# A change to a kernel

A Trainium2 kernel in Tile for eight cores. Each change is traced through the code before it is run; then its result is given, and at the end why.

## The inputs

From the reference program:

~~~python
kernel_name = 'mk_adj_preln_d4_adj_r2_9f3f6d'
~~~

The reference program's inputs, by name, type and shape, before any split over the cores:

~~~text
x: bfloat16 [8, 1024, 64]
adj: bfloat16 [1024, 1024]
L0_gnn_H: bfloat16 [1024, 64]
L0_gnn_W: bfloat16 [64, 64]
L0_gnn_W_ind: bfloat16 [64, 64]
L0_gnn_a_node: bfloat16 [64]
L0_gnn_a_gn: bfloat16 [64]
L0_gnn_a_ge: bfloat16 [64]
L0_gnn_fcW: bfloat16 [64, 128]
L0_gnn_fcb: bfloat16 [128]
L0_gnn_av: bfloat16 [128]
L1_gnn_W: bfloat16 [64, 64]
L1_gnn_a: bfloat16 [128]
L2_gnn_net_params: bfloat16 [8192]
L3_gnn_Wh: bfloat16 [8, 64, 128]
L3_gnn_bh: bfloat16 [8, 128]
L3_gnn_W_out: bfloat16 [1024, 64]
L3_gnn_b_out: bfloat16 [64]
~~~

## The kernel

This version passes the check below. Parts that the changes do not touch are left out, as marked.

~~~python
import ml_dtypes
import numpy as np
import concourse.bass as bass
import concourse.tile as tile
from concourse import mybir
from contextlib import ExitStack
F32 = mybir.dt.float32
BF = mybir.dt.bfloat16
I32 = mybir.dt.int32
I16 = mybir.dt.int16
ALU = mybir.AluOpType
ACT = mybir.ActivationFunctionType
AX = mybir.AxisListType
NEG = -1.0e30
K0 = 10
def input_shard_spec():
    return {"x": (("core_a", "core_b", "hbm"), None, None)}
def bc(ap, n):
    return ap.unsqueeze(len(ap.shape)).broadcast_to(list(ap.shape) + [n])
def bmid(ap, n):
    return ap.unsqueeze(1).broadcast_to([ap.shape[0], n, ap.shape[1]])
def exact(tc, ins, c):
    nc = tc.nc
    V, S, G, T, D = nc.vector, nc.scalar, nc.gpsimd, nc.tensor, nc.sync
    xin, X, mine, adjT, idb, idf, wcat, fcb, fcbb = (c[k] for k in ("xin", "X", "mine", "adjT", "idb", "idf", "wcat", "fcb", "fcbb"))
    with ExitStack() as es:
        wp = es.enter_context(tc.sbuf_pool(name="xw", bufs=1))
        w2 = es.enter_context(tc.sbuf_pool(name="xw2", bufs=2))
        pa = es.enter_context(tc.psum_pool(name="xpa", bufs=2))
        pb = es.enter_context(tc.psum_pool(name="xpb", bufs=4))
        def psA(shape, dt=F32):
            return pa.tile(shape, dt, name="xa", tag="a")
        def psB(shape, dt=F32):
            return pb.tile(shape, dt, name="xb", tag="b")
        def sb(shape, dt, name):
            return wp.tile(shape, dt, name="x_" + name)
        def sb2(shape, dt, name):
            return w2.tile(shape, dt, name="x_" + name, tag="x_" + name)
# ... lines 39 to 43 left out
        V.tensor_copy(out=X[:], in_=xin[:])
        def norm():
# ... lines 46 to 48 left out
            xc = sb2([128, 8, 64], F32, "xc")
# ... lines 50 to 110 left out
        hW = sb([128, 8, 64], F32, "hW")
# ... lines 112 to 122 left out
        ps = mm2(wcat[:, 65:66].broadcast_to([64, 64]), hT, 64)
        lg = sb([64, 1024], F32, "lg")
        S.copy(out=lg[:], in_=ps[:])
        V.scalar_tensor_tensor(out=lg[:], in0=lg[:], scalar=0.2, in1=lg[:], op0=ALU.mult, op1=ALU.max)
        mb = sb([64, 1024], F32, "mb")
        V.tensor_tensor(out=lg[:], in0=lg[:], in1=c["mT"], op=ALU.mult)
        V.tensor_scalar(out=mb[:], in0=c["mT"], scalar1=1.0e9, scalar2=-1.0e9, op0=ALU.mult, op1=ALU.add)
        V.tensor_tensor(out=lg[:], in0=lg[:], in1=mb[:], op=ALU.add)
        mx = sb([64, 1], F32, "mx")
        V.reduce_max(out=mx[:], in_=lg[:], axis=AX.X)
        V.tensor_scalar(out=mx[:], in0=mx[:], scalar1=-1.0, scalar2=None, op0=ALU.mult)
        al = sb([64, 1024], BF, "al")
        De = sb([64, 1], F32, "De")
        S.activation(out=al[:], in_=lg[:], func=ACT.Exp, bias=mx[:], accum_out=De[:])
        V.reciprocal(out=De[:], in_=De[:])
        ps = psB([128, 8, 64], BF)
# ... lines 139 to 141 left out
        V.tensor_copy(out=aln[:], in_=ps[:])
        ps = psB([64, 64])
# ... lines 144 to 146 left out
        V.tensor_scalar(out=ha[:, 1, :], in0=ps[:], scalar1=De[:], scalar2=None, op0=ALU.mult)
        aggx = sb([64, 64], BF, "aggx")
        V.tensor_copy(out=aggx[:], in_=ha[:, 1, :])
        he = sb([64, 64], F32, "he")
        elu(ha[:, 0, :], ha[:, 1, :], he[:])
        ps = psB([64, 2, 64])
        for i in range(2):
            T.transpose(ps[:, i, :], ha[:, i, :], idf[:64, :64])
        haT = sb([64, 2, 64], BF, "haT")
        V.tensor_copy(out=haT[:], in_=ps[:])
        ps = psB([128, 64])
        T.matmul(ps[:], lhsT=c["fcW"][:], rhs=haT[:, 0, :], start=True, stop=True)
        th = sb([128, 64], BF, "th")
        S.activation(out=th[:], in_=ps[:], func=ACT.Tanh, bias=fcb[:, 0:1])
        ps = psB([64, 2])
# ... lines 162 to 164 left out
        V.tensor_copy(out=sg[:], in_=ps[:])
        ps = psB([128, 2, 64])
# ... lines 167 to 169 left out
        V.tensor_copy(out=sgb[:], in_=ps[:])
        cf = sb([128, 8, 64], F32, "cf")
        V.tensor_tensor(out=cf[:], in0=c["mk"], in1=bmid(sgb[:, 0, :], 8), op=ALU.mult)
        be = sb([128, 8, 64], F32, "be")
        V.tensor_scalar(out=be[:], in0=c["mk"], scalar1=1.0e9, scalar2=-1.0e9, op0=ALU.mult, op1=ALU.add)
        V.tensor_tensor(out=cf[:], in0=cf[:], in1=be[:], op=ALU.add)
        m8 = sb([128, 8], F32, "m8")
        V.reduce_max(out=m8[:], in_=cf[:], axis=AX.X)
        V.tensor_tensor(out=cf[:], in0=cf[:], in1=bc(m8[:], 64), op=ALU.subtract)
        S.activation(out=cf[:], in_=cf[:], func=ACT.Exp)
        V.reduce_sum(out=m8[:], in_=cf[:], axis=AX.X)
        V.reciprocal(out=m8[:], in_=m8[:])
        V.tensor_tensor(out=cf[:], in0=cf[:], in1=bc(m8[:], 64), op=ALU.mult)
        V.tensor_tensor(out=be[:], in0=bmid(sgb[:, 1, :], 8), in1=bc(gn[:], 64), op=ALU.add)
        S.activation(out=be[:], in_=be[:], func=ACT.Tanh, scale=0.5)
        V.tensor_scalar(out=be[:], in0=be[:], scalar1=0.5, scalar2=0.5, op0=ALU.mult, op1=ALU.add)
# ... lines 186 to 207 left out
        V.tensor_copy(out=pb16[:], in_=pair[:])
# ... lines 209 to 218 left out
        V.tensor_tensor(out=ci[:], in0=s2[:, 0, :], in1=s2[:, 1, :], op=ALU.subtract)
        S.activation(out=ci[:], in_=ci[:], func=ACT.Tanh, scale=0.5)
        V.tensor_scalar(out=ci[:], in0=ci[:], scalar1=0.5, scalar2=0.5, op0=ALU.mult, op1=ALU.add)
        V.tensor_tensor(out=X[:], in0=X[:], in1=pair[:, 1], op=ALU.add)
        df = sb([128, 8, 64], F32, "df")
        V.tensor_tensor(out=df[:], in0=pair[:, 0], in1=pair[:, 1], op=ALU.subtract)
        V.tensor_tensor(out=df[:], in0=df[:], in1=bc(ci[:], 64), op=ALU.mult)
        V.tensor_tensor(out=X[:], in0=X[:], in1=df[:], op=ALU.add)
# ... lines 227 to 234 left out
        ps = mm2(c["w1c"][:, 65:66].broadcast_to([64, 128]), hT)
        e2b = sb([128, 8, 128], F32, "e2b")
        S.copy(out=e2b[:].rearrange("p a b -> p (a b)"), in_=ps[:])
# ... lines 238 to 250 left out
        V.tensor_tensor(out=X[:], in0=X[:], in1=df[:], op=ALU.add)
# ... lines 252 to 268 left out
        V.tensor_copy(out=hT3[:], in_=transp(h)[:])
        h3 = sb([128, 8, 64], BF, "h3")
        V.tensor_copy(out=h3[:], in_=h[:])
# ... lines 272 to 292 left out
        ps = psB([128, 8, 64])
# ... lines 294 to 296 left out
        V.tensor_copy(out=h2[:], in_=ps[:])
        h2T = transp(h2)
        attend(scores(h2T, h2T), h2, o1)
        V.tensor_tensor(out=o1[:], in0=o1[:], in1=bmid(c["bof"][:], 8), op=ALU.add)
        V.scalar_tensor_tensor(out=o1[:], in0=o1[:], scalar=0.01, in1=o1[:], op0=ALU.mult, op1=ALU.max)
        V.tensor_tensor(out=mine[:], in0=X[:], in1=o1[:], op=ALU.add)
def kernel(tc, ins, outs):
    nc = tc.nc
    V, S, G, T, D = nc.vector, nc.scalar, nc.gpsimd, nc.tensor, nc.sync
    out = outs[0]
    with ExitStack() as es:
        cp = es.enter_context(tc.sbuf_pool(name="const", bufs=1))
        esW = es.enter_context(ExitStack())
        wp = esW.enter_context(tc.sbuf_pool(name="work", bufs=1))
        w2 = esW.enter_context(tc.sbuf_pool(name="work2", bufs=2))
# ... lines 312 to 326 left out
        S.dma_start(out=con[:], in_=c1[:, :])
        idb = con[:, 0:128]
        trib = con[:, 128:256]
        con2 = cp.tile([128, 2057], BF, name="con2")
        jdiag = con2[:, 2048:2056]
        idp = con2[:, 0:1024].rearrange("p (a b) -> p a b", a=8)
        sel = con2[:, 1024:2048].rearrange("p (a b) -> p a b", a=8)
        Hn = cp.tile([128, 8, 64], BF, name="Hn")
        w0 = cp.tile([64, 64], BF, name="w0")
        D.dma_start(out=w0[:], in_=ins["L0_gnn_W"][:, :])
        wcat = cp.tile([64, 130], BF, name="wcat")
        avec = cp.tile([64, 3], BF, name="avec")
        for i, k in enumerate(["L0_gnn_a_gn", "L0_gnn_a_node", "L0_gnn_a_ge"]):
            (S if i == 1 else D).dma_start(out=avec[:, i : i + 1], in_=ins[k].rearrange("(p o) -> p o", o=1))
        S.dma_start(out=wcat[:, 66:130], in_=ins["L0_gnn_W_ind"][:, :])
        S.dma_start(out=Hn[:], in_=ins["L0_gnn_H"].rearrange("(p t) e -> p t e", t=8))
# ... lines 343 to 347 left out
        G.dma_start(out=fcW[:], in_=ins["L0_gnn_fcW"][:, :])
        fcbb = cp.tile([128, 2], BF, name="fcbb")
        G.dma_start(out=fcbb[:, 0:1], in_=ins["L0_gnn_fcb"].rearrange("(p o) -> p o", o=1))
        G.dma_start(out=fcbb[:, 1:2], in_=ins["L0_gnn_av"].rearrange("(p o) -> p o", o=1))
# ... lines 352 to 363 left out
        for g2 in range(2):
            D.dma_start(out=wpad[g2 * 64 : (g2 + 1) * 64, g2], in_=ins["L3_gnn_Wh"].rearrange("h c d -> c h d"))
# ... lines 366 to 368 left out
        onesb = cp.tile([128, 128], BF, name="onesb")
        G.memset(onesb[:], 1.0)
        kc5 = cp.tile([128, K0 // 2], F32, name="kc5")
        for g2 in range(2):
            gr = slice(g2 * 64, g2 * 64 + 64)
            for i in range(K0 // 2):
                G.memset(kc5[gr, i : i + 1], float(2 * i + g2 + 1))
# ... lines 376 to 380 left out
        half = cp.tile([128, 1], F32, name="half")
        G.memset(half[:], 0.5)
# ... lines 383 to 385 left out
        G.tensor_copy(out=idf[:], in_=idb)
        nidb = cp.tile([128, 128], BF, name="nidb")
        G.tensor_scalar(out=nidb[:], in0=idb, scalar1=-1.0, scalar2=None, op0=ALU.mult)
        zrow = cp.tile([1, 512], BF, name="zrow")
        G.memset(zrow[:], 0.0)
        X = cp.tile([128, 8, 64], F32, name="X")
        adjn_v = adjn[:].rearrange("p t (m s) -> p t s m", s=8)
        adjT = cp.tile([128, 8, 1024], BF, name="adjT")
        def center(src, dt, st=None):
            if st is None:
# ... lines 396 to 428 stand in the diff
                T.transpose(ps[:, i * 128 : (i + 1) * 128], src[:, hf * 4 + i, :], idb)
            sl = slice(hf * 512, hf * 512 + 512)
            if E is S:
# ... lines 432 to 442 left out
        def psA(shape, dt=F32):
            return pa.tile(shape, dt, name="psa", tag="a")
        def psB(shape, dt=F32):
            return pb.tile(shape, dt, name="psb", tag="b")
        def psG(shape, dt=F32):
            return pg.tile(shape, dt, name="psg", tag="g")
        def psT(shape, dt=F32):
            return pt.tile(shape, dt, name="pst", tag="t")
        def psQ(shape, dt=F32):
            return pq.tile(shape, dt, name="psq_", tag="q")
        def adjT_mm(tm):
            ps = (psT if tm % 2 == 0 else psB)([128, 8, 128], BF)
            for t in range(8):
                T.transpose(ps[:, t, :], adjn_v[:, t, tm, :], idb)
            return ps
        def adjT_ev(tm, ps):
            (S.copy if tm % 2 == 0 else V.tensor_copy)(out=adjT[:, tm, :].rearrange("p (t n) -> p t n", t=8), in_=ps[:])
        ET = mybir.EngineType
# ... lines 461 to 470 stand in the diff
        xc, y, rstd = center(xin, BF)
        transp(psB, xc, 0, hT, S)
        w0T = cp.tile([64, 64], BF, name="w0T")
        V.tensor_copy(out=w0T[:], in_=psw[:])
# ... lines 475 to 501 stand in the diff
        hWf = wp.tile([128, 64, 8], BF, name="hWf")
        gs = cp.tile([128, 8, 2], F32, name="gs")
        sn = wp.tile([128, 8], F32, name="sn")
        hww = wp.tile([128, 8, 65], BF, name="hww")
        tqs = [(slice(0, 3), 3), (slice(3, 6), 3), (slice(6, 8), 2)]
        pw_ = []
        for tt, n in tqs:
            ps = psB([128, 3, 130])
            for i in range(n):
                t = tt.start + i
# ... lines 512 to 517 stand in the diff
            T.matmul(psr[:, c], lhsT=tri2[:].rearrange("p a b -> p (a b)"), rhs=mT[0:64, c * 512 : (c + 1) * 512], start=True, stop=True)
        V.scalar_tensor_tensor(out=sn[:], in0=gs[:, :, 1], scalar=0.2, in1=gs[:, :, 1], op0=ALU.mult, op1=ALU.max)
        S.activation(out=hww[:, :, 64], in_=sn[:], func=ACT.Exp, bias=c0[:])
# ... lines 521 to 559 stand in the diff
        bmb = wp.tile([128, K0, 8], BF, name="bmb")
        cfb = wp.tile([128, K0, 8], BF, name="cfb")
        L = K0 // 2
        def slot_mm(k, ths=(0, 1)):
            if 0 in ths:
                kps[k] = psA([128, 8, 2, 64])
            for th in ths:
                hs = slice(th * 4, th * 4 + 4)
                T.matmul(kps[k][:, hs], lhsT=nidb[:], rhs=hW[:, hs].unsqueeze(2).broadcast_to([128, 4, 2, 64]), start=True, stop=False)
                for t in range(th * 4, th * 4 + 4):
                    T.matmul(kps[k][:, t].rearrange("p k f -> p (k f)"), lhsT=oh[:, k, t * 128 : (t + 1) * 128], rhs=aggx[:].rearrange("p k f -> p (k f)"), start=False, stop=(t % 4 == 3))
        def slot_ev(k):
            dk[k] = w2.tile([128, 2, 64, 8], BF, name="dk", tag="kx")
            S.copy(out=dk[k][:].rearrange("p k f t -> p t k f"), in_=kps[k][:])
        def slot_mix(k):
            bk = bmb[:, 2 * k : 2 * k + 2, :].unsqueeze(2).broadcast_to([128, 2, 64, 8])
            z[k] = w2.tile([128, 2, 64, 8], BF, name="hz", tag="hpe")
            V.tensor_tensor(out=z[k][:], in0=dk[k][:], in1=bk, op=ALU.mult)
            V.tensor_tensor(out=z[k][:], in0=z[k][:], in1=hwb, op=ALU.add)
            ez[k] = w2.tile([128, 2, 64, 8], BF, name="hez", tag="hpT")
            S.activation(out=ez[k][:], in_=z[k][:], func=ACT.Exp)
        def slot_elu(k):
            V.tensor_scalar(out=ez[k][:], in0=ez[k][:], scalar1=1.0, scalar2=-1.0, op0=ALU.min, op1=ALU.add)
            V.tensor_tensor(out=ez[k][:], in0=ez[k][:], in1=z[k][:], op=ALU.max)
            ck = cfb[:, 2 * k : 2 * k + 2, :].unsqueeze(2).broadcast_to([128, 2, 64, 8])
            ec[k] = w2.tile([128, 2, 64, 8], BF, name="hec", tag="hec")
            (V if k == L - 1 else G).tensor_tensor(out=ec[k][:], in0=ez[k][:], in1=ck, op=ALU.mult)
# ... lines 587 to 615 stand in the diff
        be = wp.tile([128, 8, K0], F32, name="be")
        V.tensor_tensor(out=be[:], in0=sc[:, :, :, 1], in1=bc(gs[:, :, 0], K0), op=ALU.add)
        V.tensor_tensor(out=be[:], in0=be[:], in1=sc[:, :, :, 2], op=ALU.add)
        S.activation(out=be[:], in_=be[:], func=ACT.Tanh, scale=0.5)
        m8 = wp.tile([128, 8], F32, name="m8")
        V.reduce_sum(out=m8[:], in_=sc[:, :, :, 0], axis=AX.X)
        m8r = wp.tile([128, 8], F32, name="m8r")
        V.reciprocal(out=m8r[:], in_=m8[:])
        V.tensor_scalar(out=bmb[:].rearrange("p k t -> p t k"), in0=be[:], scalar1=-0.5, scalar2=0.5, op0=ALU.mult, op1=ALU.add)
        V.tensor_tensor(out=cfb[:].rearrange("p k t -> p t k"), in0=sc[:, :, :, 0], in1=bc(m8r[:], K0), op=ALU.mult)
        G.tensor_tensor(out=hwi[:, :, 0:64], in0=hwi[:, :, 0:64], in1=bc(y[:], 64), op=ALU.mult)
# ... lines 627 to 631 left out
        G.memset(lim[:, 0:1], -float(K0))
# ... lines 633 to 638 left out
        code = wp.tile([128, 1024], BF, name="code", tag="code")
# ... lines 640 to 647 left out
        def negs(ts):
            for t in ts:
                G.tensor_scalar(out=negN[:, t, :], in0=adjn[:, t, :], scalar1=-NEG, scalar2=NEG, op0=ALU.mult, op1=ALU.add)
        def code_mm(jh, jis):
            if jis.start == 0:
                cops[jh] = psQ([128, 4, 128])
            for ji in jis:
                for t in range(8):
                    T.matmul(cops[jh][:, ji, :], lhsT=adjn_v[:, t, jh * 4 + ji, :], rhs=idp[:, t, :], start=(t == 0), stop=(t == 7))
            if jis.stop == 4:
                S.copy(out=code[:, jh * 512 : (jh + 1) * 512], in_=cops[jh][:].rearrange("p a b -> p (a b)"))
        def gats(E, ss):
            for s in ss:
                E.tensor_scalar(out=gat[:, s, :], in0=rkk[:], scalar1=float(s + 1), scalar2=None, op0=ALU.is_equal)
        def adj_mul(rhs, ncol, evac, lt=adjT):
            pss = []
            for tq in range(2):
# ... lines 665 to 668 left out
                        T.matmul(ps[:, i, :], lhsT=lt[:, tm, t * 128 : (t + 1) * 128], rhs=rhs[:, tm, :], start=(tm == 0), stop=(tm == 7))
                if evac is None:
                    pss.append(ps)
# ... lines 672 to 677 stand in the diff
            tt = slice(t0, t0 + nt)
            V.tensor_scalar(out=dg[:, tt], in0=ps[:, :, 64], scalar1=1.0, scalar2=None, op0=ALU.max)
            V.reciprocal(out=dg[:, tt], in_=dg[:, tt])
            V.tensor_tensor(out=pair[:, 0, tt, :], in0=ps[:, :, 0:64], in1=bc(dg[:, tt], 64), op=ALU.mult)
            V.tensor_copy(out=dsum[:, tt], in_=ps[:, :, 64])
        for k in range(L):
            if k + 1 < L:
                slot_ev(k + 1)
                tps = [adjT_mm(2 * k), adjT_mm(2 * k + 1)]
            if k + 2 < L:
                slot_mm(k + 2)
# ... lines 689 to 691 left out
            if k > 1:
                slot_sum(k - 2)
            if k + 1 < L:
# ... lines 695 to 706 stand in the diff
                V.tensor_copy(out=w1c[:, 64:66], in_=ps[:])
# ... lines 708 to 723 stand in the diff
        thp = wp.tile([128, 4, 1024], BF, name="thp", tag="k8")
        pgv = psg[:].rearrange("p (f t) -> p t f", t=8)
        V.tensor_copy(out=pair[:, 1, 0:4], in_=pgv[:, 0:4])
        S.copy(out=pair[:, 1, 4:8], in_=pgv[:, 4:8])
        pTs_ = [w2.tile([64, 1024], BF, name=f"pT{i}", tag="hT") for i in range(2)]
        transp(psT, pair[:, 0], 0, pTs_[0], S, False)
        transp(psB, pair[:, 0], 1, pTs_[0], V, False)
        transp(psB, pair[:, 1], 0, pTs_[1], S, False)
        transp(psT, pair[:, 1], 1, pTs_[1], V, False)
        G.tensor_tensor(out=X[:], in0=xin[:], in1=pair[:, 1], op=ALU.add)
        Gbd = cp.tile([128, 8, 2, 64], BF, name="Gbd")
        Mp = wp.tile([128, 8, 2, 64], BF, name="Mp")
        for tl in (Gbd, Mp):
            G.memset(tl[0:64, :, 1, :], 0.0)
            G.memset(tl[64:128, :, 0, :], 0.0)
# ... lines 739 to 743 left out
        for i in range(2):
            for c in range(2):
                cs = slice(c * 512, (c + 1) * 512)
                ps = psB([128, 512])
                T.matmul(ps[:], lhsT=fcW[:], rhs=pTs_[i][:, cs], start=True, stop=True)
                S.activation(out=thp[:, i, cs], in_=ps[:], func=ACT.Tanh, bias=fcb[:, 0:1])
        V.tensor_scalar(out=anyb[:], in0=code[:], scalar1=1.0, scalar2=None, op0=ALU.min)
        df = wp.tile([128, 8, 64], F32, name="df", tag="s2b")
        V.tensor_tensor(out=df[:], in0=pair[:, 0], in1=pair[:, 1], op=ALU.subtract)
        V.tensor_scalar(out=df[:], in0=df[:], scalar1=0.5, scalar2=None, op0=ALU.mult)
        V.tensor_tensor(out=X[:], in0=X[:], in1=df[:], op=ALU.add)
        psr = psA([128, 2, 512])
        for c in range(2):
            T.matmul(psr[:, c], lhsT=trib, rhs=anyb[:, c * 512 : (c + 1) * 512], start=True, stop=True)
        ps = psT([128, 8])
# ... lines 759 to 764 stand in the diff
            cs = slice(c * 512, (c + 1) * 512)
            V.scalar_tensor_tensor(out=rkk[:, cs], in0=psr[:, c], scalar=1.0, in1=anyb[:, cs], op0=ALU.add, op1=ALU.mult)
        hf = slice(5, 8)
        G.tensor_tensor(out=df[:, hf], in0=df[:, hf], in1=bc(ci[:, hf], 64), op=ALU.mult)
        G.tensor_tensor(out=X[:, hf], in0=X[:, hf], in1=df[:, hf], op=ALU.add)
# ... lines 770 to 776 stand in the diff
        rstd()
        whn = cp.tile([128, 8, 65], BF, name="whn")
        G.memset(whn[:, :, 64:65], 1.0)
        ev = cp.tile([128, 8, 2], F32, name="ev")
        pws = []
        for tq in range(2):
            ps = psB([128, 4, 66])
            for i in range(4):
                t = tq * 4 + i
                T.matmul(ps[:, i, :], lhsT=hT[:, t * 128 : (t + 1) * 128], rhs=w1c[:], start=True, stop=True)
            V.tensor_tensor(out=ev[:, tq * 4 : tq * 4 + 4, :], in0=ps[:, :, 64:66], in1=bc(y[:, tq * 4 : tq * 4 + 4], 2), op=ALU.mult)
            pws.append(ps)
        Rn = cp.tile([128, 8], BF, name="Rn")
        S.activation(out=Rn[:], in_=ev[:, :, 0], func=ACT.Exp, scale=-0.8, bias=nTs[:, 0:1])
        Bj = wp.tile([128, 2, 8], F32, name="Bj")
        S.activation(out=Bj[:, 1, :], in_=ev[:, :, 1], func=ACT.Exp, scale=0.2, bias=nTs[:, 1:2])
        S.activation(out=Bj[:, 0, :], in_=ev[:, :, 1], func=ACT.Exp, bias=nT[:])
        Ar = wp.tile([128, 8, 512], BF, name="Ar", tag="k8")[:, 0:2]
        for hf in range(2):
            ps = psT([128, 512]) if hf == 0 else psQ([128, 512])
            for t in range(4):
                T.matmul(ps[:, t * 128 : (t + 1) * 128], lhsT=Rn[:, hf * 4 + t : hf * 4 + t + 1].broadcast_to([128, 128]), rhs=idb, start=True, stop=True)
            if hf == 0:
                for tq in range(2):
# ... lines 801 to 808 stand in the diff
            T.matmul(psP[q][:].rearrange("p a b -> p (a b)"), lhsT=onesb[0:1, :], rhs=zrow[:, 0:260], start=True, stop=False)
        for tm in range(8):
            V.tensor_scalar(out=Pm[:, tm, :], in0=Ar.rearrange("p a b -> p (a b)"), scalar1=Bj[:, 1, tm : tm + 1], scalar2=Bj[:, 0, tm : tm + 1], op0=ALU.mult, op1=ALU.max)
            E = G if tm in (0, 1, 2) else V
            E.tensor_tensor(out=Pm[:, tm, :], in0=Pm[:, tm, :], in1=adjT[:, tm, :], op=ALU.mult)
# ... lines 814 to 816 left out
        wT = wp.tile([128, 8, 128], BF, name="wT")
        psw = psQ([128, 8, 128], BF)
# ... lines 819 to 839 stand in the diff
        S.copy(out=bhf[:], in_=psw[:])
        S.copy(out=bhb[:], in_=psw[:])
        psw = psQ([128, 64])
# ... lines 843 to 851 stand in the diff
        dmn = wp.tile([128, 8], F32, name="dmn")
        st2 = w2.tile([128, 8, 6], F32, name="ln_st", tag="ln_st")
        for tq in range(2):
            tt = slice(tq * 4, tq * 4 + 4)
            V.reciprocal(out=dg[:, tt], in_=psP[tq][:, :, 64])
            V.tensor_tensor(out=o1[:, tt, :], in0=psP[tq][:, :, 0:64], in1=bc(dg[:, tt], 64), op=ALU.mult)
            S.activation(out=ez1[:, tt, :], in_=o1[:, tt, :], func=ACT.Exp)
        for tq in range(2):
            tt = slice(tq * 4, tq * 4 + 4)
            V.scalar_tensor_tensor(out=X[:, tt, :], in0=o1[:, tt, :], scalar=0.0, in1=X[:, tt, :], op0=ALU.max, op1=ALU.add)
        for tq in range(2):
            tt = slice(tq * 4, tq * 4 + 4)
            V.scalar_tensor_tensor(out=X[:, tt, :], in0=ez1[:, tt, :], scalar=1.0, in1=X[:, tt, :], op0=ALU.min, op1=ALU.add)
            for t in range(tq * 4, tq * 4 + 4):
                V.bn_stats(out=st2[:, t, :], in_=X[:, t, :])
# ... lines 867 to 889 stand in the diff
            for i in range(4):
                t = tq * 4 + i
                T.matmul(ps[:, i, :], lhsT=zT[:, t * 128 : (t + 1) * 128], rhs=w2g[:, 0, :], start=True, stop=True)
            tt = slice(tq * 4, tq * 4 + 4)
# ... lines 894 to 905 stand in the diff
            if t0 == 0:
                S.activation(out=zn[:, 0:4], in_=ps[:], func=ACT.Relu)
# ... lines 908 to 910 left out
        zT = w2.tile([64, 1024], BF, name="zT2", tag="hT")
        transp(psB, zn, 0, zT, S, False)
        transp(psB, zn, 1, zT, V, False)
        zw = w2.tile([128, 8, 64], BF, name="zw", tag="zw")
        for tq in range(2):
# ... lines 916 to 919 left out
            tt = slice(tq * 4, tq * 4 + 4)
            if tq == 0:
# ... lines 922 to 946 stand in the diff
        order.close()
        qq = wp.tile([128, 8, 1024], BF, name="qq", tag="p20")
        qq = qq[:].rearrange("p a b -> p (a b)")
        Qbd = qq.rearrange("p (q g h t) -> p q g h t", q=64, g=2, h=8)
# ... lines 951 to 957 stand in the diff
        pS = esB.enter_context(tc.psum_pool(name="pS", bufs=2))
        pN = esB.enter_context(tc.psum_pool(name="pN", bufs=1))
# ... lines 960 to 964 left out
        hT = w2.tile([128, 8, 64], BF, name="hT3", tag="hT")
        for hf, pool, tag in ((0, pT, "t"), (1, p2, "h2")):
            ps = pool.tile([128, 4, 64], BF, name="psT", tag=tag)
            for t in range(4):
                for g2 in range(2):
                    gs_ = slice(g2 * 64, g2 * 64 + 64)
                    T.transpose(ps[gs_, t, :], h[gs_, hf * 4 + t, :], idb[gs_, gs_])
            if hf == 0:
                S.copy(out=hT[:, 0:4], in_=ps[:])
# ... lines 974 to 979 left out
        def mask0():
            ps = pT.tile([128, 128], F32, name="psc", tag="t")
            for j in range(8):
                T.matmul(ps[:], lhsT=wjm[:, :, j], rhs=idb, start=(j == 0), stop=(j == 7))
            S.copy(out=kc[:], in_=ps[:])
        def mask1():
            for c in range(2):
                mps[c] = pk.tile([128, 4, 128], F32, name="psm", tag="k")
                for i in range(4):
                    T.matmul(mps[c][:, i], lhsT=Si[:, c * 4 + i].rearrange("p g t -> p (g t)"), rhs=kc[:], start=True, stop=True)
                S.copy(out=kb[:, c * 4 : c * 4 + 4], in_=mps[c][:])
        def mask2():
            for c in range(2):
                cs = slice(c * 4, c * 4 + 4)
                V.tensor_tensor(out=kb[:, cs], in0=kb[:, cs], in1=pwr[:].unsqueeze(2).broadcast_to([128, 4, 128]), op=ALU.bitwise_and)
                V.tensor_scalar(out=MB[:, cs], in0=kb[:, cs], scalar1=0.0, scalar2=-NEG, op0=ALU.is_equal, op1=ALU.mult)
        masks = {2: mask0, 4: mask1, 7: mask2}
        for hd in range(8):
# ... lines 998 to 1002 left out
            S.copy(out=Qbd[0:64, :, 0, hd, :], in_=ps[0:64].rearrange("p t q -> p q t"))
# ... lines 1004 to 1017 left out
        def cat_relu(ps, hd, E):
            ct = w2.tile([128, 2, 2, 128], BF, name="ct", tag="ct")
            for i in range(2):
                if E is V:
                    V.tensor_scalar(out=ct[:, i], in0=ps[:, i], scalar1=bhf[:, hd + i : hd + i + 1], scalar2=0.0, op0=ALU.add, op1=ALU.max)
                else:
                    S.activation(out=ct[:, i], in_=ps[:, i], func=ACT.Relu, bias=bhf[:, hd + i : hd + i + 1])
            return ct
        def cat_out(v, hd, ct):
# ... lines 1027 to 1031 left out
            if hd == 6:
                pv = po.rearrange("c (q g t) -> c q g t", q=8, g=2)
                S.activation(out=h2v[:, 0, v * 8 : v * 8 + 8], in_=pv[0:64], func=ACT.Identity, scale=0.99, bias=cbo[0:64])
                V.tensor_scalar(out=h2v[:, 1, v * 8 : v * 8 + 8], in0=pv[64:128], scalar1=0.99, scalar2=cbo[64:128], op0=ALU.mult, op1=ALU.add)
        kxs, kns, pes, pTl, kps = {}, {}, {}, {}, {}
        def gather(B, hf, out=True):
            if hf == 0:
                kxs[B] = w2.tile([128, 8, 128], BF, name="kx", tag="kx")
            q0 = B * 8 + hf * 4
            ps = pk.tile([128, 8, 16, 4], F32, name="psk", tag="k")
            for j in range(8):
                for g2 in range(2):
                    T.matmul(ps[g2 * 64 : (g2 + 1) * 64, j], lhsT=h[:, j, :], rhs=gv[:, j, g2, :, q0 : q0 + 4], start=True, stop=True)
            kps[B, hf] = ps
            if out:
                gather_out(B, hf)
        def gather_out(B, hf):
            S.copy(out=kxs[B][:, hf * 4 : hf * 4 + 4].rearrange("p q (s j) -> p q s j", j=8), in_=kps[B, hf][:].rearrange("p j s q -> p q s j"))
        def score(B, hf):
            ps = pS.tile([128, 4, 128], F32, name="pss", tag="s")
            T.matmul(ps[:], lhsT=sel[:, B], rhs=MB[:, hf * 4 : hf * 4 + 4, :], start=True, stop=False)
            for ii in range(4):
                i = hf * 4 + ii
                T.matmul(ps[:, ii, :], lhsT=Qbd[:, B * 8 + i].rearrange("p g h t -> p (g h t)"), rhs=kxs[B][:, i, :], start=False, stop=(ii == 3))
            V.tensor_reduce(out=rmx[:, B * 8 + hf * 4 : B * 8 + hf * 4 + 4], in_=ps[:], axis=AX.X, op=ALU.min)
# ... lines 1057 to 1080 left out
        with tc.manual_schedule(engines={ET.PE, ET.DVE, ET.Activation}):
# ... lines 1082 to 1084 left out
            for B in range(9):
                v, c0 = (B - 3) // 2, 0 if B % 2 else 4
                if B < 8:
                    pss = [score(B, 0)]
# ... lines 1089 to 1143 left out
        ps = pU.tile([128, 8, 64], BF, name="psh", tag="u")
        for t in range(8):
            T.transpose(ps[:, t, :], h2T[:, t * 128 : (t + 1) * 128], idb[:64, :64])
        V.tensor_tensor(out=h2[:, :, 0:64], in0=ps[:], in1=bmid(bof[:], 8), op=ALU.add)
# ... lines 1148 to 1151 left out
        for t in range(8):
# ... lines 1153 to 1172 left out
            if t % 4 == 3:
                tt = slice(t - 3, t + 1)
# ... lines 1175 to 1208 left out
        with tc.collective(replica_groups=[list(range(8))], shared_outs=[every[:]], sems=1) as cc:
# ... lines 1210 to 1213 left out
~~~

## The check

Each version is built for the chip and then run in the instruction-level simulator with its race detector on. The run must end, and the outputs must be finite and agree with the reference within bounds. A version can fail by a data race, a semaphore race, a deadlock, NaN or inf, wrong values, a read of memory that it has not written, or a refusal by the build. The simulator fills memory that was never written with NaN and refuses most reads of bytes that still belong to an earlier tile. Tile gives a tile its slot at its first write; tiles of one tag take their slots in the order in which the code first writes them, while other ready work may be reordered; a deadlock over slots is found when the kernel is built.

## Change 1, to the kernel above

~~~diff
--- before.py
+++ after.py
@@ -396,33 +396,42 @@
                 st = w2.tile([128, 8, 6], F32, name="ln_st", tag="ln_st")
                 for t in range(8):
                     V.bn_stats(out=st[:, t, :], in_=src[:, t, :])
-            mn = w2.tile([128, 8], F32, name="ln_m", tag="ln_m")
+            mn, dd, vv, y, u = (w2.tile([128, 8], F32, name="ln_" + k, tag="ln_" + k) for k in "mdvyu")
+            xc = wp.tile([128, 8, 64], dt, name="ln_x", tag="s2b")
+            def half_c(hf):
+                V.scalar_tensor_tensor(out=xc[:, hf], in0=src[:, hf], scalar=2.0, in1=bc(mn[:, hf], 64), op0=ALU.mult, op1=ALU.subtract)
             V.tensor_tensor(out=mn[:], in0=st[:, :, 1], in1=st[:, :, 4], op=ALU.add)
-            xc = wp.tile([128, 8, 64], dt, name="ln_x", tag="s2b")
-            for hf in (slice(0, 4), slice(4, 8)):
-                V.scalar_tensor_tensor(out=xc[:, hf], in0=src[:, hf], scalar=2.0, in1=bc(mn[:, hf], 64), op0=ALU.mult, op1=ALU.subtract)
-            y = w2.tile([128, 8], F32, name="ln_y", tag="ln_y")
-            def rstd():
-                dd = w2.tile([128, 8], F32, name="ln_d", tag="ln_d")
-                V.tensor_tensor(out=dd[:], in0=st[:, :, 1], in1=st[:, :, 4], op=ALU.subtract)
-                vv = w2.tile([128, 8], F32, name="ln_v", tag="ln_v")
-                V.tensor_tensor(out=vv[:], in0=st[:, :, 2], in1=st[:, :, 5], op=ALU.add)
-                V.tensor_tensor(out=dd[:], in0=dd[:], in1=dd[:], op=ALU.mult)
-                V.tensor_scalar(out=vv[:], in0=vv[:], scalar1=4.0 / 64, scalar2=4e-5, op0=ALU.mult, op1=ALU.add)
-                V.tensor_tensor(out=vv[:], in0=vv[:], in1=dd[:], op=ALU.add)
+            V.tensor_tensor(out=dd[:], in0=st[:, :, 1], in1=st[:, :, 4], op=ALU.subtract)
+            V.tensor_tensor(out=vv[:], in0=st[:, :, 2], in1=st[:, :, 5], op=ALU.add)
+            half_c(slice(0, 4))
+            V.tensor_tensor(out=dd[:], in0=dd[:], in1=dd[:], op=ALU.mult)
+            V.tensor_scalar(out=vv[:], in0=vv[:], scalar1=4.0 / 64, scalar2=4e-5, op0=ALU.mult, op1=ALU.add)
+            half_c(slice(4, 8))
+            V.tensor_tensor(out=vv[:], in0=vv[:], in1=dd[:], op=ALU.add)
+            def rstd(*fill):
+                fill = list(fill)
+                def gap():
+                    if fill:
+                        fill.pop(0)()
+                gap()
                 V.tensor_scalar(out=y[:].bitcast(I32), in0=vv[:].bitcast(I32), scalar1=-0.5, scalar2=float(0x5F3759DF), op0=ALU.mult, op1=ALU.add)
-                u = w2.tile([128, 8], F32, name="ln_u", tag="ln_u")
                 for _ in range(2):
+                    gap()
                     V.tensor_tensor(out=u[:], in0=y[:], in1=y[:], op=ALU.mult)
+                    gap()
                     V.scalar_tensor_tensor(out=u[:], in0=u[:], scalar=-0.5, in1=vv[:], op0=ALU.mult, op1=ALU.mult)
+                    gap()
                     V.scalar_tensor_tensor(out=y[:], in0=u[:], scalar=1.5, in1=y[:], op0=ALU.add, op1=ALU.mult)
+                while fill:
+                    gap()
             return xc, y, rstd
         def norm_bound(ps, col, name):
             T.matmul(ps[:], lhsT=col.broadcast_to([64, 128]), rhs=col, start=True, stop=True)
             b = cp.tile([128, 1], F32, name=name)
-            V.tensor_scalar(out=b[:], in0=ps[:], scalar1=66.0, scalar2=None, op0=ALU.mult)
-            G.tensor_tensor(out=b[:], in0=b[:], in1=half[:], op=ALU.pow)
-            return b, lambda: V.tensor_scalar(out=b[:], in0=b[:], scalar1=-1.0, scalar2=None, op0=ALU.mult)
+            def first():
+                V.tensor_scalar(out=b[:], in0=ps[:], scalar1=66.0, scalar2=None, op0=ALU.mult)
+                G.tensor_tensor(out=b[:], in0=b[:], in1=half[:], op=ALU.pow)
+            return b, first, lambda: V.tensor_scalar(out=b[:], in0=b[:], scalar1=-1.0, scalar2=None, op0=ALU.mult)
         def transp(pool, src, hf, o, E, relu=True):
             ps = pool([64, 512], BF)
             for i in range(4):
@@ -461,10 +470,9 @@
         order = ExitStack()
         order.enter_context(tc.manual_schedule(engines={ET.PE, ET.DVE, ET.Activation, ET.Pool}))
         aggx = cp.tile([128, 2, 64], BF, name="aggx")
-        scx = wp.tile([128, 2, 3], BF, name="scx")
-        for tl in (aggx, scx):
-            G.memset(tl[0:64, 1], 0.0)
-            G.memset(tl[64:128, 0], 0.0)
+        G.memset(aggx[0:64, 1], 0.0)
+        G.memset(aggx[64:128, 0], 0.0)
+        G.tensor_copy(out=wcat[:, 0:64], in_=w0[:])
         psw = psQ([64, 64], BF)
         T.transpose(psw[:], w0[:], idb[:64, :64])
         hT = w2.tile([64, 1024], BF, name="hT0", tag="hT")
@@ -475,27 +483,20 @@
         psw = psQ([64, 2])
         T.matmul(psw[:], lhsT=w0T[:], rhs=avec[:, 0:2], start=True, stop=True)
         V.tensor_copy(out=wcat[:, 64:66], in_=psw[:])
-        V.tensor_copy(out=wcat[:, 0:64], in_=w0[:])
         transp(psB, xc, 1, hT, S)
-        c0, c0_neg = norm_bound(psT([128, 1]), wcat[:, 65:66], "c0")
+        c0, c0_first, c0_neg = norm_bound(psT([128, 1]), wcat[:, 65:66], "c0")
         mk = cp.tile([128, 8, 2, 64], BF, name="mk")
-        V.tensor_scalar(out=mk[:], in0=Hn[:].unsqueeze(2).broadcast_to([128, 8, 2, 64]), scalar1=0.0, scalar2=None, op0=ALU.is_gt)
         fcb = cp.tile([128, 2], F32, name="fcb")
-        V.tensor_copy(out=fcb[:], in_=fcbb[:])
         aab = wp.tile([128, 2], BF, name="aab")
-        V.scalar_tensor_tensor(out=aab[:, 0:1], in0=fcbb[:, 1:2], scalar=-1.0, in1=fcbb[:, 1:2], op0=ALU.mult, op1=ALU.max)
-        V.tensor_scalar(out=aab[:, 1:2], in0=fcbb[:, 1:2], scalar1=-1.0, scalar2=None, op0=ALU.mult)
-        psb = psQ([128, 1])
-        T.matmul(psb[:], lhsT=onesb[:], rhs=aab[:, 0:1], start=True, stop=True)
         nmx = wp.tile([128, 1], F32, name="nmx")
-        V.tensor_scalar(out=nmx[:], in0=psb[:], scalar1=-1.0, scalar2=None, op0=ALU.mult)
-        psm = psA([128, 1024], BF)
-        mT = cp.tile([128, 1024], BF, name="mT")
-        for t in range(8):
-            T.transpose(psm[:, t * 128 : (t + 1) * 128], mk[:, t].rearrange("p a e -> p (a e)"), idb)
-        rstd()
-        c0_neg()
-        S.copy(out=mT[:], in_=psm[:])
+        rstd(
+            c0_first,
+            lambda: V.tensor_copy(out=fcb[:], in_=fcbb[:]),
+            lambda: V.scalar_tensor_tensor(out=aab[:, 0:1], in0=fcbb[:, 1:2], scalar=-1.0, in1=fcbb[:, 1:2], op0=ALU.mult, op1=ALU.max),
+            lambda: V.tensor_scalar(out=aab[:, 1:2], in0=fcbb[:, 1:2], scalar1=-1.0, scalar2=None, op0=ALU.mult),
+            lambda: V.tensor_scalar(out=mk[:], in0=Hn[:].unsqueeze(2).broadcast_to([128, 8, 2, 64]), scalar1=0.0, scalar2=None, op0=ALU.is_gt),
+            c0_neg,
+        )
         hW = cp.tile([128, 8, 64], BF, name="hW")
         hwi = cp.tile([128, 8, 65], BF, name="hwi")
         G.memset(hwi[:, :, 64:65], 1.0)
@@ -512,6 +513,12 @@
                 T.matmul(ps[:, i, :], lhsT=hT[:, t * 128 : (t + 1) * 128], rhs=wcat[:], start=True, stop=True)
             V.tensor_tensor(out=gs[:, tt, :], in0=ps[:, :n, 64:66], in1=bc(y[:, tt], 2), op=ALU.mult)
             pw_.append(ps)
+        mT = cp.tile([128, 1024], BF, name="mT")
+        psm = [psT([128, 512], BF), psQ([128, 512], BF)]
+        for c in range(2):
+            for t in range(4):
+                T.transpose(psm[c][:, t * 128 : (t + 1) * 128], mk[:, c * 4 + t].rearrange("p a e -> p (a e)"), idb)
+            S.copy(out=mT[:, c * 512 : (c + 1) * 512], in_=psm[c][:])
         rk = cp.tile([128, 1024], BF, name="rk")
         psr = psA([128, 2, 512])
         for c in range(2):
@@ -521,39 +528,38 @@
         for (tt, n), ps in zip(tqs, pw_):
             V.tensor_tensor(out=hW[:, tt], in0=ps[:, :n, 0:64], in1=bc(y[:, tt], 64), op=ALU.mult)
             S.copy(out=hwi[:, tt, 0:64], in_=ps[:, :n, 66:130])
-        G.tensor_copy(out=hWf[:].rearrange("p f t -> p t f"), in_=hW[:])
         V.tensor_tensor(out=hww[:, :, 0:64], in0=hW[:], in1=hww[:, :, 64:65].broadcast_to([128, 8, 64]), op=ALU.mult)
         ps = psB([128, 65])
         for t in range(8):
             T.matmul(ps[:], lhsT=mk[:, t].rearrange("p a e -> p (a e)"), rhs=hww[:, t, :], start=(t == 0), stop=(t == 7))
-        for c in range(2):
+        oh = wp.tile([128, K0 // 2, 1024], BF, name="oh", tag="p20")
+        def rank(c):
             cs = slice(c * 512, (c + 1) * 512)
             V.scalar_tensor_tensor(out=rk[:, cs], in0=psr[:, c], scalar=1.0, in1=mT[:, cs], op0=ALU.add, op1=ALU.mult)
-        oh = wp.tile([128, K0 // 2, 1024], BF, name="oh", tag="p20")
-        def one_hot(E, i):
-            E.tensor_scalar(out=oh[:, i, :], in0=rk[:], scalar1=kc5[:, i : i + 1], scalar2=None, op0=ALU.is_equal)
+        def one_hot(i):
+            V.tensor_scalar(out=oh[:, i, :], in0=rk[:], scalar1=kc5[:, i : i + 1], scalar2=None, op0=ALU.is_equal)
         D0 = wp.tile([128, 2], F32, name="D0")
         V.reciprocal(out=D0[:, 1:2], in_=ps[:, 64:65])
         ha = wp.tile([128, 2, 64], F32, name="ha")
         he = wp.tile([128, 64], F32, name="he")
+        S.activation(out=he[:], in_=ps[:, 0:64], func=ACT.Exp, scale=D0[:, 1:2])
         for g2 in range(2):
             gr = slice(g2 * 64, g2 * 64 + 64)
             S.activation(out=aggx[gr, g2], in_=ps[gr, 0:64], func=ACT.Copy, scale=D0[gr, 1:2])
-            if g2 == 0:
-                S.activation(out=he[:], in_=ps[:, 0:64], func=ACT.Exp, scale=D0[:, 1:2])
         V.tensor_scalar(out=ha[:, 1, :], in0=ps[:, 0:64], scalar1=D0[:, 1:2], scalar2=None, op0=ALU.mult)
-        one_hot(G, 3)
-        one_hot(V, 0)
         V.tensor_copy(out=D0[:, 0:1], in_=ps[:, 64:65])
+        rank(0)
         V.tensor_scalar(out=he[:], in0=he[:], scalar1=1.0, scalar2=-1.0, op0=ALU.min, op1=ALU.add)
         V.tensor_tensor(out=ha[:, 0, :], in0=ha[:, 1, :], in1=he[:], op=ALU.max)
-        one_hot(G, 4)
+        rank(1)
+        for tt, n in tqs:
+            S.copy(out=hWf[:, :, tt].rearrange("p f t -> p t f"), in_=hW[:, tt])
         psh = psB([64, 2, 64])
         for i in (1, 0):
             T.transpose(psh[:, i, :], ha[0:64, i, :], idf[:64, :64])
-        one_hot(V, 1)
         haT = wp.tile([64, 2, 64], BF, name="haT")
         V.tensor_copy(out=haT[:], in_=psh[:])
+        one_hot(0)
         hwb = hWf[:].unsqueeze(1).broadcast_to([128, 2, 64, 8])
         psg = psG([128, 512])
         dk, z, ez, ec, kps = {}, {}, {}, {}, {}
@@ -587,29 +593,35 @@
         def slot_sum(k):
             for i in range(2):
                 T.matmul(psg[:], lhsT=idb, rhs=ec[k][:, i].rearrange("p f t -> p (f t)"), start=(k + i == 0), stop=(k + i == L))
-        slot_mm(0, (0,))
+        psb = psQ([128, 1])
+        T.matmul(psb[:], lhsT=onesb[:], rhs=aab[:, 0:1], start=True, stop=True)
         pst = psB([128, 64])
         T.matmul(pst[:], lhsT=fcW[:], rhs=haT[:, 0, :], start=True, stop=True)
         th = wp.tile([128, 64], BF, name="th")
         S.activation(out=th[:], in_=pst[:], func=ACT.Tanh, bias=fcb[:, 0:1])
         pss = psB([128, 2])
-        for g2 in range(2):
-            T.matmul(pss[g2 * 64 : (g2 + 1) * 64, 1:2], lhsT=haT[:, 1, :], rhs=avec[:, 2:3], start=True, stop=True)
-        one_hot(V, 2)
+        grs = [slice(g2 * 64, g2 * 64 + 64) for g2 in range(2)]
+        for gr in grs:
+            T.matmul(pss[gr, 1:2], lhsT=haT[:, 1, :], rhs=avec[:, 2:3], start=True, stop=True)
+        V.tensor_scalar(out=nmx[:], in0=psb[:], scalar1=-1.0, scalar2=None, op0=ALU.mult)
+        one_hot(1)
+        slot_mm(0, (0,))
+        for gr in grs:
+            T.matmul(pss[gr, 0:1], lhsT=th[:], rhs=fcbb[:, 1:2], start=True, stop=True)
         slot_mm(0, (1,))
-        for g2 in range(2):
-            T.matmul(pss[g2 * 64 : (g2 + 1) * 64, 0:1], lhsT=th[:], rhs=fcbb[:, 1:2], start=True, stop=True)
-        grs = [(g2, slice(g2 * 64, g2 * 64 + 64)) for g2 in range(2)]
-        for g2, gr in grs:
-            V.tensor_copy(out=scx[gr, g2, 1:2], in_=pss[gr, 1:2])
-            S.activation(out=scx[gr, g2, 0:1], in_=pss[gr, 0:1], func=ACT.Exp, bias=nmx[gr])
-        for g2, gr in grs:
-            V.tensor_tensor(out=scx[gr, g2, 2:3], in0=pss[gr, 1:2], in1=scx[gr, g2, 1:2], op=ALU.subtract)
+        sx = wp.tile([128, 3], BF, name="sx")
+        V.tensor_copy(out=sx[:, 1:2], in_=pss[:, 1:2])
+        one_hot(2)
+        V.tensor_tensor(out=sx[:, 2:3], in0=pss[:, 1:2], in1=sx[:, 1:2], op=ALU.subtract)
+        S.activation(out=sx[:, 0:1], in_=pss[:, 0:1], func=ACT.Exp, bias=nmx[:])
         slot_ev(0)
+        one_hot(3)
+        one_hot(4)
         psS = psB([128, 8, K0, 3])
-        for t in range(8):
-            for i in range(L):
-                T.matmul(psS[:, t, 2 * i : 2 * i + 2, :].rearrange("p k c -> p (k c)"), lhsT=oh[:, i, t * 128 : (t + 1) * 128], rhs=scx[:].rearrange("p k c -> p (k c)"), start=True, stop=True)
+        for i in range(L):
+            for t in range(8):
+                for g2, gr in enumerate(grs):
+                    T.matmul(psS[:, t, 2 * i + g2, :], lhsT=oh[gr, i, t * 128 : (t + 1) * 128], rhs=sx[gr, :], start=True, stop=True)
         slot_mm(1)
         sc = wp.tile([128, 8, K0, 3], F32, name="sc")
         V.tensor_copy(out=sc[:], in_=psS[:])
@@ -672,6 +684,10 @@
                 else:
                     evac(ps, tq * 4, 4)
             return pss
+        def warm(n):
+            ps = psA([128, 2, 512])
+            for i in range(n):
+                T.matmul(ps[:, i % 2], lhsT=idb, rhs=adjT[:, 0, 0:512], start=True, stop=True)
         pair = wp.tile([128, 2, 8, 64], BF, name="pair")
         dg = wp.tile([128, 8], F32, name="dg")
         def ev0(ps, t0, nt):
@@ -695,12 +711,8 @@
                 adjT_ev(2 * k, tps[0])
                 adjT_ev(2 * k + 1, tps[1])
             if k == 0:
-                negs(range(0, 2))
-            if k == 2:
-                code_mm(0, range(0, 2))
-            if k == 3:
-                code_mm(0, range(2, 4))
-                code_mm(1, range(0, 2))
+                negs(range(0, 3))
+            if k == 1:
                 w1c = cp.tile([64, 66], BF, name="w1c")
                 ps = psB([64, 2])
                 T.matmul(ps[:], lhsT=w1[:], rhs=a1[:], start=True, stop=True)
@@ -708,16 +720,21 @@
                 psw = psB([64, 64], BF)
                 T.transpose(psw[:], w1[:], idb[:64, :64])
                 V.tensor_copy(out=w1c[:, 0:64], in_=psw[:])
-                nT, nT_neg = norm_bound(psB([128, 1]), w1c[:, 65:66], "nT")
-            if k == 4:
-                code_mm(1, range(2, 4))
+            if k == 2:
+                nT, nT_first, nT_neg = norm_bound(psB([128, 1]), w1c[:, 65:66], "nT")
+                nT_first()
+                code_mm(0, range(0, 2))
+            if k == 3:
+                code_mm(0, range(2, 4))
                 nT_neg()
                 nTs = wp.tile([128, 2], F32, name="nTs")
                 for i in range(2):
                     V.tensor_scalar(out=nTs[:, i : i + 1], in0=nT[:], scalar1=(0.8, 0.2)[i], scalar2=None, op0=ALU.mult)
         ips = adj_mul(hwi, 65, None)
+        code_mm(1, range(0, 2))
         slot_elu(L - 1)
         slot_sum(L - 2)
+        code_mm(1, range(2, 4))
         for tq in range(2):
             ev0(ips[tq], tq * 4, 4)
         slot_sum(L - 1)
@@ -759,6 +776,7 @@
         for t in range(8):
             for i in range(2):
                 T.matmul(ps[:, t : t + 1], lhsT=thp[:, i, t * 128 : (t + 1) * 128], rhs=fcbb[:, 1:2] if i == 0 else aab[:, 1:2], start=(i == 0), stop=(i == 1))
+        warm(7)
         ci = wp.tile([128, 8], F32, name="ci")
         S.activation(out=ci[:], in_=ps[:], func=ACT.Tanh, scale=0.5)
         for c in range(2):
@@ -770,7 +788,7 @@
         for t in range(5):
             V.scalar_tensor_tensor(out=X[:, t], in0=df[:, t], scalar=ci[:, t : t + 1], in1=X[:, t], op0=ALU.mult, op1=ALU.add)
         xc, y, rstd = center(X, BF)
-        gats(G, range(0, 4))
+        negs(range(3, 8))
         hT = w2.tile([64, 1024], BF, name="hT1", tag="hT")
         transp(psB, xc, 0, hT, S)
         transp(psB, xc, 1, hT, S)
@@ -801,8 +819,10 @@
                     tt = slice(tq * 4, tq * 4 + 4)
                     V.tensor_tensor(out=whn[:, tt, 0:64], in0=pws[tq][:, :, 0:64], in1=bc(y[:, tt], 64), op=ALU.mult)
             S.copy(out=Ar[:, hf], in_=ps[:])
-        gats(V, range(4, 7))
-        G.tensor_scalar(out=X[:], in0=X[:], scalar1=-1.0, scalar2=None, op0=ALU.add)
+        gats(V, range(0, 3))
+        neg1 = cp.tile([128, 1], F32, name="neg1")
+        G.memset(neg1[:], -1.0)
+        S.activation(out=X[:], in_=X[:], func=ACT.Identity, bias=neg1[:])
         Pm = wp.tile([128, 8, 1024], BF, name="Pm", tag="p20")
         psP = [psB([128, 4, 65]) for _ in range(2)]
         for q in range(2):
@@ -819,21 +839,26 @@
         for hd in range(8):
             for g2 in range(2):
                 T.transpose(psw[:, hd, g2 * 64 : (g2 + 1) * 64], wpad[0:64, 0, hd, :], idb[:64, :64])
+        warm(3)
         S.copy(out=wT[:], in_=psw[:])
         acc(3)
+        warm(2)
         acc(0)
+        warm(2)
         psw = psT([128, 8, 64])
         for hd in range(8):
             T.matmul(psw[:, hd, :], lhsT=wT[:, hd, :], rhs=wT[:, hd, 0:64], start=True, stop=True)
         for g2 in range(2):
             S.activation(out=Gbd[g2 * 64 : (g2 + 1) * 64, :, g2, :], in_=psw[g2 * 64 : (g2 + 1) * 64], func=ACT.Copy, scale=-1.0)
         acc(4)
+        warm(2)
         psw = psQ([128, 8, 64])
         for hd in range(8):
             T.matmul(psw[:, hd, :], lhsT=wT[:, hd, :], rhs=wo[:, hd, :], start=True, stop=True)
         for g2 in range(2):
             S.activation(out=Mp[g2 * 64 : (g2 + 1) * 64, :, g2, :], in_=psw[g2 * 64 : (g2 + 1) * 64], func=ACT.Copy, scale=0.01 / 0.99)
         acc(5)
+        warm(2)
         acc(1)
         psw = psT([128, 8], BF)
         T.transpose(psw[:], bh8[:], idb[:8, :8])
@@ -843,9 +868,13 @@
         T.matmul(psw[:], lhsT=onesb[0:1, :], rhs=bo1[:], start=True, stop=True)
         S.copy(out=bof[:], in_=psw[:])
         squares(range(0, 2))
+        warm(2)
         acc(6)
+        warm(2)
         acc(7)
         acc(2)
+        warm(9)
+        gats(V, range(3, 5))
         o1 = wp.tile([128, 8, 64], F32, name="o1")
         ez1 = wp.tile([128, 8, 64], F32, name="ez1", tag="s2b")
         D1 = wp.tile([128, 8], F32, name="D1")
@@ -867,23 +896,22 @@
         gkv = gat[:].rearrange("m s (j g) -> m g (s j)", j=8)
         cdv = code[:].rearrange("m (j g) -> m g j", j=8)
         wjm = wp.tile([128, 128, 8], BF, name="wjm", tag="idp")
-        wjs = dict(g=0)
+        wjs = {"g": 0}
         def wj(n):
             for g in range(wjs["g"], wjs["g"] + n):
                 gh, gi = g // 64, g % 64
                 if gi == 0:
-                    wjs["ps"] = psQ([128, 64, 8])
-                T.matmul(wjs["ps"][:, gi, :], lhsT=gkv[:, g], rhs=cdv[:, g], start=True, stop=True)
+                    wjs[gh] = (psQ, psT)[gh]([128, 64, 8])
+                T.matmul(wjs[gh][:, gi, :], lhsT=gkv[:, g], rhs=cdv[:, g], start=True, stop=True)
             wjs["g"] += n
         def wj_ev(gh):
-            S.copy(out=wjm[:, gh * 64 : gh * 64 + 64, :], in_=wjs["ps"][:])
+            S.copy(out=wjm[:, gh * 64 : gh * 64 + 64, :], in_=wjs[gh][:])
             G.tensor_tensor(out=wjm[:, gh * 64 : gh * 64 + 64, :], in0=wjm[:, gh * 64 : gh * 64 + 64, :], in1=bmid(jdiag, 64), op=ALU.mult)
         xc, y, rstd = center(X, BF, st2)
         zT = w2.tile([64, 1024], BF, name="hT2", tag="hT")
         transp(psB, xc, 0, zT, S)
         transp(psB, xc, 1, zT, S)
         rstd()
-        gats(G, range(7, 11))
         zw = w2.tile([128, 8, 64], BF, name="zw", tag="zw")
         for tq in range(2):
             ps = psB([128, 4, 64])
@@ -894,12 +922,11 @@
             V.tensor_tensor(out=zw[:, tt], in0=ps[:], in1=bc(y[:, tt], 64), op=ALU.mult)
         squares(range(2, 5))
         zn = w2.tile([128, 8, 64], BF, name="zn", tag="zw")
-        gats(V, range(11, 16))
+        gats(V, range(5, 11))
         G.memset(wo2[:], 0.0)
         G.tensor_copy(out=wo2[:, :, 1, :], in_=wo[:])
         Si = wp.tile([128, 8, 16, 8], BF, name="Si")
         G.tensor_copy(out=Si[:], in_=idb.rearrange("p (g i) -> p i g", i=8).unsqueeze(3).broadcast_to([128, 8, 16, 8]))
-        negs(range(2, 6))
         pwr = cp.tile([128, 1], I16, name="pwr")
         G.tensor_copy(out=pwr[:], in_=con2[:, 2056:2057])
         def evz(ps, t0, nt):
@@ -922,25 +949,26 @@
                 S.copy(out=zw[:, tt], in_=ps[:])
             else:
                 V.tensor_copy(out=zw[:, tt], in_=ps[:])
-            wj(16)
+        gats(V, range(11, 16))
         squares(range(5, 8))
         def ev2(ps, t0, nt):
             V.scalar_tensor_tensor(out=X[:, t0 : t0 + nt, :], in0=ps[:], scalar=0.0, in1=X[:, t0 : t0 + nt, :], op0=ALU.max, op1=ALU.add)
         adj_mul(zw, 64, ev2)
         V.reciprocal(out=D1[:], in_=dg[:])
-        wj(32)
+        wj(64)
         wj_ev(0)
         S.activation(out=junk[:], in_=rk[:], func=ACT.Relu, bias=lim[:, 0:1], accum_out=fm[:, 0:1])
         S.activation(out=junk[:], in_=rkk[:], func=ACT.Relu, bias=lim[:, 1:2], accum_out=fm[:, 1:2])
-        psw = psT([128, 1])
+        psw = psB([128, 1])
         for hd in range(8):
             for g2 in range(2):
                 T.matmul(psw[:], lhsT=wo2[:, hd, g2 : g2 + 2].rearrange("p a c -> p (a c)"), rhs=bhb[:, hd : hd + 1], start=(hd == 0 and g2 == 0), stop=(hd == 7 and g2 == 1))
         S.activation(out=cbo[:], in_=psw[:], func=ACT.Copy, scale=0.01)
         xc, y, rstd = center(X, F32)
+        wj(64)
+        warm(6)
         rstd()
-        wj(64)
-        wj_ev(1)
+        V.tensor_tensor(out=wjm[:, 64:128, :], in0=wjs[1][:], in1=bmid(jdiag, 64), op=ALU.mult)
         h = w2.tile([128, 8, 64], BF, name="ln_h", tag="ln_h")
         for hf in (slice(0, 4), slice(4, 8)):
             V.scalar_tensor_tensor(out=h[:, hf], in0=xc[:, hf], scalar=0.0, in1=bc(y[:, hf], 64), op0=ALU.max, op1=ALU.mult)
@@ -951,7 +979,6 @@
         qz = qq.rearrange("p (q g r) -> p q g r", q=64, g=2)
         G.memset(qz[0:64, :, 1, :], 0.0)
         G.memset(qz[64:128, :, 0, :], 0.0)
-        negs(range(6, 8))
         esA.close()
         esB = ExitStack()
         pk = esB.enter_context(tc.psum_pool(name="pk", bufs=2))
~~~

### Trace

1. Hunks in order.
- `center`: `mn, dd, vv, y, u` become two-buffer tiles made at once; centring and variance interleave; `rstd(*fill)` runs callbacks between its steps; `norm_bound` returns a `first` callback.
- Setup: `scx` and its memsets go; `wcat[:, 0:64]` is written by Pool; the c0, `mk`, `fcb`, `aab` work moves into `rstd(...)`.
- `mT`: one psA tile becomes a psT and a psQ tile of [128, 512] BF.
- `hWf` moves from Pool to ScalarE; `rank`, `one_hot` reordered, all one-hots on VectorE.
- Scores: `scx` [128, 2, 3] becomes `sx` [128, 3]; psS is written by 64-row matmuls over `gr`; `psb` moves later.
- `warm(n)`: unread matmuls into psA. `negs`, `code_mm`, `gats` redistributed; nT moved.
- `wj`: halves in psQ and psT; second half evacuated by VectorE; `cbo` sum moves to psB; X minus 1 moves to ScalarE.

2. Are `rstd`'s callbacks all run, and in time? There is one gap before `y`, then three in each of two rounds: seven gaps for six callbacks, and `while fill` drains any rest. `c0_first` is popped first, `c0_neg` sixth. `y` is written by the bitcast operation before round one reads it, `u` before its own read. `vv` is complete in `center`. `sn`'s `S.activation(... bias=c0[:])` comes after `c0_neg`, and `mk` is written by callback five before its transposes. Closed by the popping order.

3. Does `wcat` have its bytes? Pool writes columns 0:64 from `w0`, DMA wrote 66:130, VectorE writes 64:66. The matmul with `rhs=wcat[:]` follows all three in the code, so Tile orders it. All are SBUF, legal for Pool.

4. Can psT or psQ block around `mT`? c0's psT tile is read by `c0_first`, which VectorE reaches before the `gs` products. `psw` in psQ is copied earlier. Chunk 0 transposes t=0..3, chunk 1 t=4..7, each 512 BF columns = 1 KiB, one bank. `S.copy` evacuates each, and these copies precede the Exp on ScalarE. `psb` later takes psQ after the chunk-1 copy. No backward wait is found.

5. Does the rank path order? `rank(0)` and `rank(1)` read psr and `mT`; `one_hot(0)` follows both on VectorE and reads whole `rk`. `slot_mm(0, (0,))` reads `oh[:, 0]`, written before. `slot_mm(1)` reads `oh[:, 1]`, also earlier. psr in psA is read before `slot_mm(0)` allocates `kps[0]`, so one or two buffers both serve. `hWf` is written in three slices 0:3, 3:6, 6:8, covering all eight before `slot_mix` can read it.

6. Are the pss and sx bytes written? `pss[gr, 1:2]` is written for both halves, then `pss[gr, 0:1]`. The second `start=True` clears bits, not data, so column 1 stands. `sx` columns 1, 2 and 0 are written over all 128 partitions, with `nmx` ready from `psb`. All five one-hots are issued before psS.

7. What do the psS matmuls do? The lines are `for g2, gr in enumerate(grs): T.matmul(psS[:, t, 2 * i + g2, :], lhsT=oh[gr, i, ...], rhs=sx[gr, :], start=True, stop=True)`. First trip, i=0, t=0, g2=0: operands on partitions 0:64, contraction 64, so row groups 0 and 1; output is all 128 partitions, columns 0..2. Second, g2=1: operands on 64:128, row groups 2 and 3; output all 128 partitions, columns 3..5. A middle pair, i=2, t=4: columns 120+12..134 and 135..137. Last, i=4, t=7: columns 234..236 and 237..239. There are 80 matmuls, alternating row tiles.

8. Are these two row tiles in the same bank? psS is 8*10*3 = 240 fp32 = 960 bytes, one bank. Each output covers all four quadrants. So successive writes come from different row tiles into the same bank and the same quadrants. The Trainium skill's PSUM page states that different row tiles cannot access one bank at the same time, that software must synchronise them, and that such writes raise a collision, or give silently wrong sums at one or two columns. Three columns is not listed, but disjoint columns do not make the access legal.

9. Does anything order the pair? Both are on the PE queue. Queue order alone is what Tile gives two TensorE instructions, and the Trainium skill's TensorE page describes matmuls at distinct row groups running concurrently, started about 4 ns apart. No instruction between g2=0 and g2=1 touches psS, no semaphore is attached, and `manual_schedule` fixes only issue order. The in-order completion that page gives does not stop the overlap. The removed version read all 128 rows of `oh` against a zero-padded `scx`, a full-height tile, so it had no such pair. The pss matmuls differ: both `gr` use `haT` or `th` from the same starting partition, and outputs fall in different quadrants. The suspicion stands.

10. Would values also be wrong? Rows 0:64 of `oh[:, i]` match slot 2i+1 in `kc5` and rows 64:128 match 2i+2, so indices 2i and 2i+1 are filled as before. Arithmetic is unchanged, which leaves only the bank conflict.

11. Does `warm` hazard anything? It writes psA `[128, 2, 512]`, two banks, full 128 rows, from `idb` and the finished `adjT[:, 0, 0:512]`. `warm(7)` may wait for psr's reader, the VectorE `rkk` line; that needs only psr and `anyb`, both earlier, so no cycle.

12. Do the redistributed pieces stay complete? `negs` runs 0:3 and 3:8; `gats` 0:3, 3:5, 5:11, 11:16; `code_mm(0)` 0:2, 2:4, and `code_mm(1)` likewise before `anyb`. All `gats` precede `wj(64)`. `nT_first` precedes `nT_neg` and `nTs`. The 128 `wj` steps split 64 into psQ and 64 into psT, each [128, 64, 8] fp32 = one bank. The VectorE product has one PSUM input and one SBUF input, hence legal. The body of `squares` is left out; nothing is concluded from it.

13. `neg1` is memset before ScalarE reads it as bias, and X is fp32 in SBUF, so the shift is legal.

14. Weighing: slot order, coverage and operand rules close on the printed lines. The one open place is psS, where alternating row tiles 0:64 and 64:128 write one bank in the same quadrants with only queue order between them. It occurs on every schedule. The forecast is a failure as a PSUM bank conflict there; the remaining chance is that the detector takes PE queue order as sufficient.

Verdict before the run: it fails with a data race (chance of passing: 27 in 100).

### Result

The version failed with a data race.

~~~text
concourse.bass_interp.WorkerRaceCondition: Worker process crashed during simulation: 1 (exit code 1), 2 (exit code 1), 3 (exit code 1), 4 (exit code 1), 5 (exit code 1), 6 (exit code 1), 7 (exit code 1), 8 (exit code 1)
Worker 1 raised bass_rust.PsumBankConflict: PSUM bank conflict (core 0): PE WRITE(psb_373) and the earlier PE WRITE(psb_373) both use PSUM bank 2, partitions 0-31, and nothing orders them: the earlier instruction is PE instruction #110 and engine PE is only synchronized with PE instructions through #98. PSUM collision: two Tensor Engine matmuls from different row tiles (stationary operands at SBUF partitions 0 and 64, tiling mode 64x128) write the same PSUM bank quadrant (partitions 0-127 and 0-127) without ordering. The PE array runs different row tiles of one tiling mode concurrently; on trn [cut]
Prior Instruction I-374 :  PE Matmult wait:S[Activation_88]>=16 out=[dt.float32@psb_373_set:[[240, 128], [1, 3]]] in=[dt.bfloat16@sx_364_set:[[3, 64], [1, 3]], dt.bfloat16@oh_314_set:[[5120, 64], [1, 128]]] start_tensor_calc=True stop_tensor_calc=True tile_size=(64, 128) tile_position=(0, 0) ldweights=False  layer=timed_kernel
Current Instruction I-375 :  PE Matmult out=[dt.float32@psb_373_set+3:[[240, 128], [1, 3]]] in=[dt.bfloat16@sx_364_set+192:[[3, 64], [1, 3]], dt.bfloat16@oh_314_set+327680:[[5120, 64], [1, 128]]] start_tensor_calc=True stop_tensor_calc=True tile_size=(64, 128) tile_position=(64, 0) ldweights=False  layer=timed_kernel
Prior Instruction Traceback:
File "kernel.py", line 624, in kernel
T.matmul(psS[:, t, 2 * i + g2, :], lhsT=oh[gr, i, t * 128 : (t + 1) * 128], rhs=sx[gr, :], start=True, stop=True)
~~~

## Trying a fix

Steps 7 to 9 found this fault: I-374 and I-375 are the g2=0 and g2=1 matmuls of `psS`, tile positions (0, 0) and (64, 0), both in bank 2 of psb_373. Each row tile needs its own PSUM tile; the 64-row operands can stay.

~~~diff
--- before.py
+++ after.py
@@ -618,12 +618,13 @@
         one_hot(3)
         one_hot(4)
-        psS = psB([128, 8, K0, 3])
+        psS = [psB([128, 8, L, 3]), psT([128, 8, L, 3])]
         for i in range(L):
             for t in range(8):
                 for g2, gr in enumerate(grs):
-                    T.matmul(psS[:, t, 2 * i + g2, :], lhsT=oh[gr, i, t * 128 : (t + 1) * 128], rhs=sx[gr, :], start=True, stop=True)
+                    T.matmul(psS[g2][:, t, i, :], lhsT=oh[gr, i, t * 128 : (t + 1) * 128], rhs=sx[gr, :], start=True, stop=True)
         slot_mm(1)
         sc = wp.tile([128, 8, K0, 3], F32, name="sc")
-        V.tensor_copy(out=sc[:], in_=psS[:])
+        for g2 in range(2):
+            V.tensor_copy(out=sc[:].rearrange("p t (k g) c -> p g t k c", g=2)[:, g2], in_=psS[g2][:])
         be = wp.tile([128, 8, K0], F32, name="be")
         V.tensor_tensor(out=be[:], in0=sc[:, :, :, 1], in1=bc(gs[:, :, 0], K0), op=ALU.add)
~~~

Each tile takes 8*5*3 = 120 fp32, 480 bytes, so each bank sees one row tile only. The psT slot was last used by `psm[0]`, whose ScalarE copy comes earlier, and VectorE empties it before `adjT_mm(0)`. The two copies interleave slots 2i and 2i+1 over all ten columns of `sc`. The remaining risks are a psT use in left-out lines and a later fault, in the warm or `wj` work, that this stop hid. Chance of passing: 82 in 100.

The patched version passed the check.

The run confirms that one PSUM tile per row tile ends the race and that values agree; the patched version was not run on a chip. The patch cures the fault and adds no wait between the paired matmuls. It keeps the 64-row operands and the alternating order. It gives up one VectorE copy for two and holds the psT slot until its copy ends. The hunks of change 1 passed together; none was tested alone.

## Why change 1 failed

The deciding rule is on the Trainium skill's PSUM page: different row tiles must not write one bank quadrant at the same time, and software has to order them. Before the change, the zero-padded `scx` let one 128-row matmul cover both halves, so no row-tile pair existed.

A chip is exposed to the same conflict. The page reports error 1004 at four or more columns and silently wrong sums at one or two; the matmuls here write three, a width between those two measured cases, and the rule holds at any width.

The trace in hindsight. The forecast of a data race was right, and by the reported cause. Steps 7 to 9 decided it, and they hold: they traced the row tiles, placed both in one bank over all four quadrants, and found only queue order between them. Step 14's doubt, whether the detector accepts PE queue order, is settled: it does not for different row tiles of one tiling mode that write the same PSUM bank quadrant.

Step 11 reasoned without the left-out pool sizes, and step 12 left `squares` open because its body is not printed. The patched version keeps the `warm`, `wj`, `rstd` and pool-order changes, and under the check it passes with them.

To carry over. When a zero-padded full-height matmul is split into matmuls on partition halves, check whether the two row tiles write the same PSUM bank quadrant. If they do, keep their writes apart in time with a real wait, or give each row tile its own PSUM tile, which needs no wait between the matmuls. Neither disjoint columns nor TensorE queue order separates them.
